# A change to a kernel

A Trainium2 kernel in raw Bass. Each change is traced through the code before it is run; then its result is given, and at the end why.

## The inputs

The reference program's inputs, by name, type and shape:

~~~text
L0_attn_x: float32 [2, 1024, 128]
L0_attn_Wq: float32 [128, 128]
L0_attn_bq: float32 [128]
L0_attn_Wk: float32 [128, 128]
L0_attn_bk: float32 [128]
L0_attn_Wv: float32 [128, 128]
L0_attn_bv: float32 [128]
L0_attn_Wm: float32 [128, 128]
L0_attn_bm: float32 [128]
L0_ffn_Wg: float32 [16, 128]
L0_ffn_We_gate: float32 [16, 64, 128]
L0_ffn_We_up: float32 [16, 64, 128]
L0_ffn_We_down: float32 [16, 128, 64]
L0_ffn_Ws_gate: float32 [256, 128]
L0_ffn_Ws_up: float32 [256, 128]
L0_ffn_Ws_down: float32 [128, 256]
L0_ffn_Wsg: float32 [1, 128]
~~~

## The kernel

This version passes the check below. Parts that the changes do not touch are left out, as marked.

~~~python
import concourse.bass as bass
from concourse import mybir
from contextlib import ExitStack
F32 = mybir.dt.float32
F32R = mybir.dt.float32r
BF16 = mybir.dt.bfloat16
U32 = mybir.dt.uint32
ALU = mybir.AluOpType
ACT = mybir.ActivationFunctionType
AX = mybir.AxisListType
P = 128
D = 128
B, S = 2, 1024
T = B * S
NT = T // P
CH = 512
TC = CH // P
NCH = T // CH
E, MH, SH = 16, 64, 256
EH = E * MH + SH
NF = EH // P
NR = E + 1
H, HS = 16, 8
SCALE = HS ** -0.5
NQ = 4
HQ = H // NQ
TB = S // P
CB = S // CH
ROWS = 9 * HS
SHIFT = ROWS
VC = HS + 1
EPS = 1e-5
BIG = -1e30
HALF0 = [(0, h, i, 0) for i in range(TC) for h in range(HQ)]
HALF1 = [(1, h, i, p) for i in range(TC) for h in range(HQ) for p in range(2)]
OLD = 5
TURNS = HALF0[:OLD] + ["max1"] + HALF0[OLD:] + HALF1[:2] + ["max0"] + HALF1[2:]
NTURN = len(TURNS)
UNITS = [(cc, j) for cc in range(CB) for j in range(TC * (cc + 1))]
NU = len(UNITS)
NN = B * NQ
def unit_shape(cc, j):
    q0 = max(CH * cc, P * j)
    return q0, CH * (cc + 1) - q0, P * j >= CH * cc
def turn_no(N, k):
    if N == NN:
        return NN * NTURN - 1
    return N * NTURN + k - (1 if N or k > OLD else 0)
def turns_at():
    def cost(turn):
        half, h, i, piece = (0, 0, 0, 0) if isinstance(turn, str) else turn
        return 150 + (CH if half > piece else (i + 1) * P)
    slots = [(u, h) for u in range(NU) for h in range(HQ)]
    share = [unit_shape(*UNITS[u])[1] + 100 for u, h in slots]
    total, all_turns = sum(share), sum(map(cost, TURNS))
    at, k, spent, time = {}, 0, 0, 0
    for slot, w in zip(slots, share):
        at[slot] = []
        time += w
        while k < NTURN and (spent + cost(TURNS[k]) / 2) * total <= time * all_turns:
            at[slot].append(k)
            spent += cost(TURNS[k])
            k += 1
    at[slots[-1]] += range(k, NTURN)
    return at
TURNS_AT = turns_at()
EARLY = TURNS.index("max0")
NPB = 3
NLAST = ((NN - 1) * NU + 1) * HQ
G_BANK, U_BANKS, C_BANK, EXTRA_BANK, Y_BANK, FRONT_BANK, SIDE_BANK = 0, (1, 2), 3, 4, 5, 6, 7
O_BANK, A_BANKS, ST_BANKS = 0, (1, 2, 3, 4), (5, 6, 7)
LAST_BANKS = (4, 6, 7, 5)
PROJ_BANKS = (1, 2, 3)
FRONT_BANK2 = 3
EARLY_KS = [k for k in range(EARLY) if k != OLD]
EARLY_TURNS = len(EARLY_KS)
def early_at():
    blocks = [(NCH - 2, 9)] + [(NCH - 1, f) for f in (0, 1, 2, 3, 4, 7, 8, 9)]
    return {(b, half): EARLY_KS[2 * i + half] for i, b in enumerate(blocks) for half in range(2)}
EARLY_AT = early_at()
TWO_FROM = 2 * 3
SECOND_Y = {(CB, 0): 0, (CB, 4): 1, (NCH - 1, 4): 2}
def st_bank(i):
    return ST_BANKS[i % len(ST_BANKS)] if i < NLAST else LAST_BANKS[(i - NLAST) % len(LAST_BANKS)]
def bank_of(a):
    if a < EARLY_TURNS:
        return FRONT_BANK if a > TWO_FROM and a % 2 else EXTRA_BANK
    return A_BANKS[a % len(A_BANKS)]
def turns_before(a):
    if a < EARLY_TURNS:
        return a - 1 if a > TWO_FROM else a
    return max(EARLY_TURNS, a - len(A_BANKS) + 1)
def macaron(nc, x_in, w_gate, w_up, w_down, w_route, Wq, bq, Wk, bk, Wv, bv, Wm, bm, out):
    ctx = ExitStack()
    with ctx:
        def sb(name, shape, dt=F32):
            return ctx.enter_context(nc.sbuf_tensor(name, shape, dt))
        def sem(name):
            return ctx.enter_context(nc.semaphore(name))
        x = sb("x", [P, NT, D])
        wgh = sb("wgh", [P, NF, P], F32R)
        wgl = sb("wgl", [P, NF, P], F32R)
        wuh = sb("wuh", [P, NF, P], F32R)
        wul = sb("wul", [P, NF, P], F32R)
# ... lines 105 to 109 left out
        wk = sb("wk", [P, P])
        wv = sb("wv", [P, P])
        wm = sb("wm", [P, P])
        bqk = sb("bqk", [P, 2])
        bqs = sb("bqs", [P, 1])
        bvc = sb("bvc", [P, 1])
        bmb = sb("bmb", [P, P])
        ident = sb("ident", [P, P])
        identb = sb("identb", [P, P], BF16)
        sel = sb("sel", [3 * NR, NF, P], BF16)
        iota_e = sb("iota_e", [P, E])
        neg_half = sb("neg_half", [P, TC])
        mask = sb("mask", [P, CH], BF16)
        st = sb("st", [P, 2, TC, 6])
        mv = sb("mv", [P, 2, TC, 2])
        ve = sb("ve", [P, 2, TC])
        rstd = sb("rstd", [P, 2, TC])
        xn = sb("xn", [P, 2, TC, D])
        xTh = sb("xTh", [P, 2, CH], F32R)
        xTl = sb("xTl", [P, 2, CH], F32R)
        xTa = sb("xTa", [P, CH])
        lgT = sb("lgT", [NR, CH])
        lg = sb("lg", [P, TC, NR])
        mx8 = sb("mx8", [P, TC, 8])
        ix8 = sb("ix8", [P, TC, 8], U32)
# ... lines 135 to 137 left out
        rw = sb("rw", [P, 3, TC])
        e1 = sb("e1", [P, TC, E])
        e2 = sb("e2", [P, TC, E])
        cf = sb("cf", [P, TC, NR])
        cr = sb("cr", [P, TC, NR])
        cp = sb("cp", [P, TC, 3, NR], BF16)
        cT = sb("cT", [3 * NR, 2, CH], BF16)
        Qs = sb("Qs", [P, NQ, CB, HQ, CH], BF16)
        Ks = sb("Ks", [P, NQ, CB, HQ, CH], BF16)
        pads = sb("pads", [P - ROWS, 2, CH], BF16)
        Vs = sb("Vs", [P, B, TB, H, VC])
        mmx = sb("mmx", [P, 2, 2, HQ, TC])
        m2 = sb("m2", [P, 2, HQ, TC, 2])
        srow = sb("srow", [HQ * TC, 2, 2, P], BF16)
        oT = sb("oT", [P, B, NQ, S])
        rec = sb("rec", [P, TC, H])
        at, atT = xn[:, 1, :, :], xTa
        pr = sb("pr", [P, NPB, HQ, CH])
        hh = sb("hh", [P, 2, CH], F32R)
        hl = sb("hl", [P, 2, CH], F32R)
        hid = pr[:].rearrange("p b h t -> p (b h) t")
        sg, su, hid_h, yT = hid[:, 0:2, :], hid[:, 2:5, :], hid[:, 5:7, :], hid[:, 7, :]
        spare0 = oT[:, 0, :, :].rearrange("p n t -> p (n t)")
        wg_in = spare0[:, 0:EH].rearrange("p (f q) -> p f q", q=P)
        wu_in = spare0[:, EH:2 * EH].rearrange("p (f q) -> p f q", q=P)
# ... lines 163 to 168 left out
        ps = ctx.enter_context(nc.psum_tensor("ps", [P, 8, CH], F32))
        parts = nc.dram_tensor("parts", [B, CB, NQ, 2, 3, HS, HQ, CH], BF16, kind="Internal").ap()
# ... lines 171 to 186 left out
        vstep = sem("vstep")
        out_stored = sem("out_stored")
        FFN_SEMS = ("ve_ready", "pow_done", "xn_ready", "xT_psum", "xTh_ready", "xTl_ready", "lgT_psum", "lgT_ready",
# ... lines 190 to 193 left out
        ffn_sems = [{n: sem(f"{n}{k}") for n in FFN_SEMS} for k in range(2)]
        bqs_ready = sem("bqs_ready")
        ve2_ready, pow2_done, xn2_ready = sem("ve2_ready"), sem("pow2_done"), sem("xn2_ready")
        xTa_psum, xTa_ready = sem("xTa_psum"), sem("xTa_ready")
        qk_psum, v_psum = sem("qk_psum"), sem("v_psum")
        qf_ready, part0_ready = sem("qf_ready"), sem("part0_ready")
        rest_ready = sem("rest_ready")
        part1_ready, part2_ready = sem("part1_ready"), sem("part2_ready")
        v_ready = sem("v_ready")
        parts_stored = sem("parts_stored")
        stack_loaded = [sem(f"stack_loaded{n}") for n in range(NQ)]
        shift_loaded = [sem(f"shift_loaded{h}") for h in range(2)]
        a_psum, a_done, max1_ready = sem("a_psum"), sem("a_done"), sem("max1_ready")
        st_psum, exp_done, p_masked, pv_done = sem("st_psum"), sem("exp_done"), sem("p_masked"), sem("pv_done")
        o_ready = sem("o_ready")
        ot_psum, at_done = sem("ot_psum"), sem("at_done")
        atT_psum, atT_ready = sem("atT_psum"), sem("atT_ready")
        mo_psum, xa_added = sem("mo_psum"), sem("xa_added")
        blk = ctx.enter_context(nc.Block())
        def ge(eng, s, v):
            if v > 0:
                eng.wait_ge(s, v)
        def xs(c):
            return x[:, c * TC:(c + 1) * TC, :]
        @blk.sync
        def _(sp):
# ... lines 220 to 232 left out
            sp.wait_ge(pads_done, 1)
            for stack, value in ((Qs, 0), (Ks, 1)):
                sp.dma_start(stack[ROWS:P, :, :, :, :].rearrange("r n c h t -> r (n c h) t"),
                             pads[:, value, :].unsqueeze(1).broadcast_to([P - ROWS, NQ * CB * HQ, CH])).then_inc(pads_loaded, 16)
            def store_parts(k):
                sp.wait_ge(part2_ready, k + 1)
                for n in range(NQ):
                    sp.dma_start(parts[k // CB, k % CB, n, :, :, :, :, :].rearrange("s a d h t -> (d h) (s a) t"),
                                 qp[k % 2][n * HQ * HS:(n + 1) * HQ * HS, :, :, :].rearrange("p s a t -> p (s a) t"))\
                        .then_inc(parts_stored, 16)
            def load_stack(b, n, chunks):
                for c in chunks:
                    def stacked(w, a0, a1):
                        return parts[b, c, n, w, a0:a1, :, :, :].rearrange("a d h t -> (a d) (h t)")
                    sp.dma_start(Ks[0:ROWS, n, c, :, :].rearrange("r h t -> r (h t)"),
                                 stacked(1, 0, 3).unsqueeze(0).broadcast_to([3, 3 * HS, HQ * CH])).then_inc(stack_loaded[n], 16)
                    for a in range(3):
                        sp.dma_start(Qs[a * 3 * HS:(a + 1) * 3 * HS, n, c, :, :].rearrange("r h t -> r (h t)"),
                                     stacked(0, a, a + 1).unsqueeze(0).broadcast_to([3, HS, HQ * CH])).then_inc(stack_loaded[n], 16)
                    if b and c == 0:
                        sp.dma_start(Qs[SHIFT:SHIFT + 2, n, :, :, :].rearrange("a c h t -> a (c h) t"),
                                     pads[0:2, 0, :].unsqueeze(1).broadcast_to([2, CB * HQ, CH])).then_inc(stack_loaded[n], 16)
            def load_shift(N, half):
                sp.wait_ge(a_done, (turn_no(N, TURNS.index("max0")) if half == 0 else turn_no(N + 1, OLD)) + 1)
                for part in range(2):
                    sp.dma_start(Qs[SHIFT + part:SHIFT + part + 1, N % NQ, half, :, :].rearrange("a h t -> a (h t)"),
                                 srow[:, half, part, :]).then_inc(shift_loaded[half], 16)
            store_parts(0)
            sp.wait_ge(parts_stored, NQ * 16)
# ... lines 262 to 286 left out
        def _(pool):
            done = [0]
            def step(ins):
                done[0] += 1
                ins.then_inc(const_step, 1)
                pool.wait_ge(const_step, done[0])
            def inv_sqrt(k, ready, done, n):
                pool.wait_ge(ready, n + 1)
                pool.tensor_tensor(rstd[:, k, :], ve[:, k, :], neg_half[:], ALU.pow).then_inc(done, 1)
            def front(s, c):
                inv_sqrt(0, s["ve_ready"], s["pow_done"], c)
            def side(c):
                inv_sqrt(1, ve2_ready, pow2_done, c)
# ... lines 300 to 304 left out
            front(s, 0)
            pool.iota(iota_e[:], pattern=[[1, E]], base=0, channel_multiplier=0, allow_small_or_imprecise_dtypes=True)\
                .then_inc(iota_done, 1)
            pool.memset(pads[:, 0, :], 0.0)
# ... lines 309 to 320 left out
            def low_h(s, g):
                if g < 0:
                    return
                pool.wait_ge(s["hh_ready"], g + 1)
                pool.tensor_tensor(hl[:, g % 2, :], hid_h[:, g % 2, :], hh[:, g % 2, :].bitcast(F32), ALU.subtract)\
                    .then_inc(s["hl_ready"], 1)
            def rest(k):
                pool.wait_ge(part0_ready, 2 * k + 2)
                pool.tensor_tensor(qr[k % 2], qf[k % 2], qp[k % 2][:, :, 0, :], ALU.subtract).then_inc(rest_ready, 1)
            def part2(k):
                pool.wait_ge(part1_ready, k + 1)
                pool.tensor_tensor(qp[k % 2][:, :, 2, :], qr[k % 2], qp[k % 2][:, :, 1, :], ALU.subtract).then_inc(part2_ready, 1)
            for c in range(NCH):
                for f in range(NF):
                    if c and f == 6:
                        side(c - 1)
                    low_h(s, c * NF + f - 2)
                    if f == 0 and c + 1 < NCH:
                        front(s, c + 1)
                    if c == 0 and f == 3:
                        pool.memset(Vs[:], 1.0).then_inc(vpads_done, 1)
                    if c == 0 and f == 6:
                        step(pool.memset(mask[:], 0.0))
                        last = mask[:, CH - P:CH]
                        pool.affine_select(out=last, in_=last, compare_op=ALU.is_ge, fill=BIG, base=0,
                                           pattern=[[-1, P]], channel_multiplier=1).then_inc(mask_done, 1)
            low_h(s, NCH * NF - 2)
            low_h(s, NCH * NF - 1)
            side(NCH - 1)
            rest(NCH - 2)
            part2(NCH - 2)
            rest(NCH - 1)
            part2(NCH - 1)
            for U in range(NN * NU):
                cc, j = UNITS[U % NU]
                if unit_shape(cc, j)[2]:
                    pool.wait_ge(exp_done, (U + 1) * HQ)
                    v = pr[:, U % NPB, :, 0:P]
                    pool.affine_select(out=v, in_=v, compare_op=ALU.is_ge, fill=0.0, base=0,
                                       pattern=[[0, HQ], [1, P]], channel_multiplier=-1).then_inc(p_masked, 1)
                if U == (NN - 1) * NU + 4:
                    front(ffn_sems[1], 0)
            s = ffn_sems[1]
            for c in range(NCH):
                for f in range(NF):
                    if f == 0 and c + 1 < NCH:
                        front(s, c + 1)
                    low_h(s, c * NF + f - 2)
# ... lines 369 to 371 left out
        def _(act):
            class Ffn:
                def __init__(self, s):
                    self.s = s
                def silu(self, c, f):
                    s, g = self.s, c * NF + f
                    act.wait_ge(s["g_psum"], g + 1)
                    ge(act, s["su_done"], g - 1)
                    act.activation(sg[:, f % 2, :], ps[:, G_BANK, :], ACT.Silu).then_inc(s["sg_ready"], 1)
                def evac_xT(self, c, bank=FRONT_BANK):
                    act.wait_ge(self.s["xT_psum"], c + 1)
                    act.activation(xTh[:, c % 2, :], ps[:, bank, :], ACT.Copy).then_inc(self.s["xTh_ready"], 1)
                def evac_lgT(self, c, bank=FRONT_BANK):
                    act.wait_ge(self.s["lgT_psum"], c + 1)
                    act.activation(lgT[:], ps[0:NR, bank, :], ACT.Copy).then_inc(self.s["lgT_ready"], 1)
                def tanh(self, c):
                    act.wait_ge(self.s["dz_ready"], c + 1)
                    act.activation(th[:], dz[:], ACT.Tanh, scale=0.5).then_inc(self.s["th_ready"], 1)
                def evac_cT(self, c, bank=FRONT_BANK):
                    act.wait_ge(self.s["cT_psum"], c + 1)
                    act.activation(cT[:, c % 2, :], ps[0:3 * NR, bank, 0:CH // 2].bitcast(BF16), ACT.Copy)\
                        .then_inc(self.s["cT_ready"], 1)
                def high_h(self, g):
                    if g < 0:
                        return
                    act.wait_ge(self.s["h_ready"], g + 1)
                    ge(act, self.s["h_used"], g - 1)
                    act.activation(hh[:, g % 2, :], hid_h[:, g % 2, :], ACT.Copy).then_inc(self.s["hh_ready"], 1)
                def evac_y(self, c):
                    act.wait_ge(self.s["h_used"], (c + 1) * NF)
                    ge(act, self.s["yb_psum"], c)
                    act.activation(yT, ps[:, Y_BANK, :], ACT.Copy).then_inc(self.s["yT_ready"], 1)
                def run(self, before, after, weights_out=False):
                    for c in range(NCH):
                        for f in range(NF):
                            if c and f == 3:
                                self.evac_y(c - 1)
                            if c + 1 < NCH:
                                if f == 3:
                                    self.evac_xT(c + 1)
                                if f == 5:
                                    self.evac_lgT(c + 1)
                            before(c, f)
                            if c or f:
                                self.silu(c, f)
                            if f == 1 and (c or not weights_out):
                                self.evac_cT(c)
                            self.high_h(c * NF + f - 2)
                            after(c, f)
                            if f == 7 and c + 1 < NCH:
                                self.tanh(c + 1)
                    self.high_h(NCH * NF - 2)
                    self.high_h(NCH * NF - 1)
                    self.evac_y(NCH - 1)
            def evac_xTa(k, bank=SIDE_BANK):
                act.wait_ge(xTa_psum, k + 1)
                ge(act, v_psum, k)
                act.activation(xTa[:], ps[:, bank, :], ACT.Copy).then_inc(xTa_ready, 1)
            def evac_qk(k, s):
                act.wait_ge(qk_psum, 2 * k + s + 1)
                ge(act, part2_ready, k - 1)
                bias, scale = (bqs[:, 0:1], SCALE) if s == 0 else (bqk[:, 1:2], 1.0)
                act.activation(qf[k % 2][:, s, :], ps[:, SIDE_BANK, :], ACT.Identity, bias=bias, scale=scale).then_inc(qf_ready, 1)
            def evac_v(k):
                act.wait_ge(v_psum, k + 1)
                j = (k % CB) * TC
                if k == 0:
                    act.wait_ge(vpads_done, 1)
                act.activation(Vs[:, k // CB, j:j + TC, :, 0:HS],
                               ps[:, SIDE_BANK, :].rearrange("p (t h d) -> p t h d", h=H, d=HS), ACT.Copy).then_inc(v_ready, 1)
            def part0(k, s):
                act.wait_ge(qf_ready, 2 * k + s + 1)
                ge(act, parts_stored, (k - 1) * NQ * 16)
                act.activation(qp[k % 2][:, s, 0, :], qf[k % 2][:, s, :], ACT.Copy).then_inc(part0_ready, 1)
            def part1(k):
                act.wait_ge(rest_ready, k + 1)
                act.activation(qp[k % 2][:, :, 1, :], qr[k % 2], ACT.Copy).then_inc(part1_ready, 1)
# ... lines 449 to 466 left out
            def evac_o(K):
                N, cc = K // 2, K % 2
                act.wait_ge(pv_done, N * NU + (TC if cc == 0 else NU))
                if K == 0:
                    act.wait_ge(parts_stored, NCH * NQ * 16)
                act.activation(oT[:, N // NQ, N % NQ, cc * CH:(cc + 1) * CH], ps[:, O_BANK, :], ACT.Copy)\
                    .then_inc(o_ready, 1)
            def evac_atT(k, bank):
                act.wait_ge(atT_psum, k + 1)
                ge(act, mo_psum, k)
                act.activation(atT[:], ps[:, bank, :], ACT.Identity, bias=bvc[:, 0:1]).then_inc(atT_ready, 1)
            def side1(c, f):
                if f == 7 and c < CB:
                    evac_atT(CB + c, SIDE_BANK)
            def high(w, src, loaded):
                act.wait_ge(loaded, 16)
                act.activation(w, src, ACT.Copy).then_inc(high_parts, 1)
# ... lines 484 to 538 left out
        def _(pe):
            class Ffn:
                def __init__(self, s):
                    self.s = s
                def product(self, dst, high, low, c):
                    pe.matmul(dst, high, xTh[:, c % 2, :], start=True, stop=False)
                    pe.matmul(dst, high, xTl[:, c % 2, :], start=False, stop=False)
                    return pe.matmul(dst, low, xTh[:, c % 2, :], start=False, stop=True)
                def turn_x(self, c, bank=FRONT_BANK):
                    pe.wait_ge(self.s["xn_ready"], c + 1)
                    for t in range(TC):
                        ins = pe.transpose(ps[:, bank, t * P:(t + 1) * P], xn[:, 0, t, :], ident[:])
                    ins.then_inc(self.s["xT_psum"], 1)
                def logits(self, c, bank=FRONT_BANK):
                    pe.wait_ge(self.s["xTl_ready"], c + 1)
                    self.product(ps[0:NR, bank, :], wrh[:], wrl[:], c).then_inc(self.s["lgT_psum"], 1)
                def turn_logits(self, c, bank=FRONT_BANK):
                    pe.wait_ge(self.s["lgT_ready"], c + 1)
                    for t in range(TC):
                        ins = pe.transpose(ps[:, bank, t * NR:(t + 1) * NR], lgT[:, t * P:(t + 1) * P], ident[0:NR, 0:NR])
                    ins.then_inc(self.s["lg_psum"], 1)
                def turn_weights(self, c, bank=FRONT_BANK):
                    pe.wait_ge(self.s["cp_ready"], c + 1)
                    for t in range(TC):
                        ins = pe.transpose(ps[0:3 * NR, bank, 0:CH // 2].bitcast(BF16)[:, t * P:(t + 1) * P],
                                           cp[:, t, :, :].rearrange("p a r -> p (a r)"), identb[:])
                    ins.then_inc(self.s["cT_psum"], 1)
                def up(self, c, f, between=lambda: None):
                    s, g = self.s, c * NF + f
                    ge(pe, s["sg_ready"], g)
                    self.product(ps[:, G_BANK, :], wgh[:, f, :], wgl[:, f, :], c).then_inc(s["g_psum"], 1)
                    between()
                    ge(pe, s["su_done"], g - 1)
                    self.product(ps[:, U_BANKS[f % 2], :], wuh[:, f, :], wul[:, f, :], c).then_inc(s["u_psum"], 1)
# ... lines 573 to 595 left out
                def turn_y(self, c, bank=SIDE_BANK):
                    pe.wait_ge(self.s["yT_ready"], c + 1)
                    for t in range(TC):
                        ins = pe.transpose(ps[:, bank, t * P:(t + 1) * P], yT[:, t * P:(t + 1) * P], ident[:])
                    ins.then_inc(self.s["yb_psum"], 1)
                def run(self, early, after, weights_turned=False):
                    for c in range(NCH):
                        for f in range(NF):
                            early(c, f, 0)
                            if f == 1 and (c or not weights_turned):
                                self.up(c, f, lambda: self.turn_weights(c))
                            elif c or f:
                                self.up(c, f)
                            early(c, f, 1)
                            self.weights(c * NF + f - 1)
                            self.down(c * NF + f - 3)
                            if c + 1 < NCH:
                                if f == 2:
                                    self.turn_x(c + 1)
                                if f == 4:
                                    self.logits(c + 1)
                                if f == 5:
                                    self.turn_logits(c + 1)
                            after(c, f)
                    self.weights(NCH * NF - 1)
                    for g in range(NCH * NF - 3, NCH * NF):
                        self.down(g)
                        after(NCH, g - NCH * NF)
            first, second = Ffn(ffn_sems[0]), Ffn(ffn_sems[1])
            def turn_xa(k, bank=SIDE_BANK):
                pe.wait_ge(xn2_ready, k + 1)
                for t in range(TC):
                    ins = pe.transpose(ps[:, bank, t * P:(t + 1) * P], xn[:, 1, t, :], ident[:])
                ins.then_inc(xTa_psum, 1)
            def project_qk(k, s):
                if s == 0:
                    pe.wait_ge(xTa_ready, k + 1)
                else:
                    pe.wait_ge(qf_ready, 2 * k + 1)
                pe.matmul(ps[:, SIDE_BANK, :], (wq, wk)[s][:], xTa[:], start=True, stop=True).then_inc(qk_psum, 1)
            def project_v(k):
                pe.wait_ge(qf_ready, 2 * k + 2)
                for t in range(TC):
                    ins = pe.matmul(ps[:, SIDE_BANK, t * P:(t + 1) * P], xTa[:, t * P:(t + 1) * P], wv[:],
                                    start=True, stop=True)
                ins.then_inc(v_psum, 1)
            def side0(c, f):
                if c == NCH:
                    if f == -3:
                        pe.wait_ge(first.s["h_ready"], NCH * NF)
                        a_turn(0, EARLY)
                        a_turn(0, EARLY + 1)
                    else:
                        a_turn(0, EARLY + 4 + f)
                    return
                if c >= 2:
                    if f == 0:
                        project_qk(c - 2, 1)
                    if f == 1:
                        project_v(c - 2)
                if c >= 1:
                    if f == 4:
                        ge(pe, v_ready, c - 1)
                        first.turn_y(c - 1)
                    if f == 8:
                        turn_xa(c - 1)
                    if f == 9:
                        project_qk(c - 1, 0)
            def a_turn(N, k):
                n, a = N % NQ, turn_no(N, k)
                if k == 0:
                    pe.wait_ge(stack_loaded[n], (4 if N == 0 else 8 if N < NQ else 17) * 16)
                    if N == 0:
                        pe.wait_ge(pads_loaded, 2 * 16)
                if N == 0 and TURNS[k] == HALF1[0]:
                    pe.wait_ge(stack_loaded[0], 8 * 16)
                bank, turn = bank_of(a), TURNS[k]
                ge(pe, a_done, turns_before(a))
                if turn == "max0" or turn == "max1":
                    if turn == "max0":
                        half, M = 0, N
                        pe.wait_ge(a_done, turn_no(N, TURNS.index(HALF0[-1])) + 1)
                    else:
                        half, M = 1, N - 1
                        pe.wait_ge(max1_ready, M + 1)
                    pe.transpose(ps[0:HQ * TC, bank, 0:P],
                                 mmx[:, M % 2, half, :, :].rearrange("p h i -> p (h i)"), ident[:]).then_inc(a_psum, 1)
                    return
                half, h, i, piece = turn
                w = CH if half > piece else (i + 1) * P
                pe.matmul(ps[:, bank, 0:w], Qs[:, n, half, h, i * P:(i + 1) * P], Ks[:, n, piece, h, 0:w],
                          start=True, stop=True).then_inc(a_psum, 1)
            def early(c, f, half):
                if ((c, f), half) in EARLY_AT:
                    a_turn(0, EARLY_AT[(c, f), half])
            def scores_t(U, h):
                N, (cc, j) = U // NU, UNITS[U % NU]
                n, i = N % NQ, U * HQ + h
                ge(pe, exp_done, i + 1 - len(ST_BANKS if i < NLAST else LAST_BANKS))
                if h == 0 and j == 0:
                    pe.wait_ge(shift_loaded[cc], (N + 1) * 2 * 16)
                w = unit_shape(cc, j)[1]
                if i == NLAST:
                    pe.wait_ge(a_done, turn_no(NN, OLD) + 1)
                pe.matmul(ps[:, st_bank(i), 0:w],
                          Ks[:, n, j // TC, h, (j % TC) * P:(j % TC + 1) * P],
                          Qs[:, n, cc, h, CH - w:CH], start=True, stop=True).then_inc(st_psum, 1)
            def pv(U):
                N, (cc, j) = U // NU, UNITS[U % NU]
                q0, w, diag = unit_shape(cc, j)
                pe.wait_ge(exp_done, (U + 1) * HQ)
                if diag:
                    pe.wait_ge(p_masked, N * TB + j + 1)
                if j == 0:
                    ge(pe, o_ready, 2 * N + cc)
                for h in range(HQ):
                    ins = pe.matmul(ps[32 * h:32 * h + VC, O_BANK, CH - w:CH], Vs[:, N // NQ, j, (N % NQ) * HQ + h, :],
                                    pr[:, U % NPB, h, 0:w], start=j == 0, stop=j == TC * (cc + 1) - 1,
                                    tile_position=(0, 32 * h))
                ins.then_inc(pv_done, 1)
            def turn_o(k, i, bank):
                for n in range(NQ):
                    t0 = (k % CB) * CH + i * P
                    ins = pe.transpose(ps[:, bank, n * P:(n + 1) * P], oT[:, k // CB, n, t0:t0 + P], ident[:])
                ins.then_inc(ot_psum, 1)
            def turn_at(k, bank):
                pe.wait_ge(at_done, (k + 1) * TC)
                for t in range(TC):
                    ins = pe.transpose(ps[:, bank, t * P:(t + 1) * P], at[:, t, :], ident[:])
                ins.then_inc(atT_psum, 1)
            def project_out(k, bank):
                pe.wait_ge(atT_ready, k + 1)
                for t in range(TC):
                    ins = pe.matmul(ps[:, bank, t * P:(t + 1) * P], atT[:, t * P:(t + 1) * P], wm[:], start=True, stop=True)
                ins.then_inc(mo_psum, 1)
            def side1(c, f):
                if c == NCH:
                    return
                k = CB + c
                if c < CB:
                    if f == 0:
                        pe.wait_ge(o_ready, 2 * NN)
                        ge(pe, xa_added, k if c else 0)
                        turn_o(k, 0, SIDE_BANK)
                        turn_o(k, 1, EXTRA_BANK)
                    if f in (2, 4):
                        pe.wait_ge(at_done, k * TC + f - 1)
# ... lines 743 to 747 left out
                if (c, f) in SECOND_Y:
                    if c == CB:
                        pe.wait_ge(xa_added, NCH)
                    ge(pe, second.s["y_added"], SECOND_Y[c, f])
                    second.turn_y(SECOND_Y[c, f])
            pe.wait_ge(ident_done, 1)
            first.turn_x(0)
            pe.wait_ge(wrl_ready, 1)
            first.logits(0)
            first.turn_logits(0)
            pe.wait_ge(low_parts, 2)
            first.up(0, 0)
            pe.wait_ge(sel_done, 1)
            pe.wait_ge(attn_w_loaded, 8 * 16)
            first.run(early, side0)
            first.turn_y(NCH - 1, FRONT_BANK)
            for k in range(EARLY + 4, NTURN):
                a_turn(0, k)
                if k == EARLY + 4:
                    project_qk(NCH - 2, 1)
                if k == EARLY + 6:
                    project_v(NCH - 2)
                if k == EARLY + 11:
                    turn_xa(NCH - 1, FRONT_BANK)
                if k == EARLY + 14:
                    pe.wait_ge(v_ready, NCH - 1)
                    project_qk(NCH - 1, 0)
                if k == EARLY + 17:
                    project_qk(NCH - 1, 1)
                if k == EARLY + 20:
                    project_v(NCH - 1)
            pe.wait_ge(v_ready, NCH)
            for U in range(NN * NU):
                N, u = U // NU, U % NU
                for h in range(HQ):
                    scores_t(U, h)
                    for k in TURNS_AT[u, h]:
                        if N + 1 < NN or k == OLD:
                            a_turn(N + 1, k)
                if U:
                    pv(U - 1)
                if N == NN - 1:
                    k = 0 if u < TC else 1
                    if u in (0, TC):
                        if k == 1:
                            pe.wait_ge(xa_added, 1)
                        for i in range(3):
                            turn_o(k, i, PROJ_BANKS[i])
                    if u in (1, TC + 1):
                        pe.wait_ge(at_done, k * TC + 1)
                        turn_o(k, 3, PROJ_BANKS[0])
                    if u in (2, TC + 2):
                        turn_at(k, PROJ_BANKS[1])
                    if u in (3, TC + 3):
                        project_out(k, PROJ_BANKS[0])
                    if u == 5:
                        pe.wait_ge(at_done, TC + 3)
# ... lines 805 to 807 left out
                    if u == 8:
                        second.turn_logits(0, FRONT_BANK2)
            pv(NN * NU - 1)
            second.turn_weights(0, FRONT_BANK2)
            pe.wait_ge(xa_added, 2)
            pe.wait_ge(o_ready, 2 * NN)
            second.up(0, 0)
            second.run(lambda c, f, half: None, side1, weights_turned=True)
            pe.wait_ge(second.s["y_added"], NCH - 1)
            second.turn_y(NCH - 1)
        @blk.vector
        def _(dve):
            steps = [0]
            def step(ins):
                steps[0] += 1
                ins.then_inc(vstep, 1)
                dve.wait_ge(vstep, steps[0])
            def statistics(k, c, ready):
# ... lines 826 to 830 left out
                step(ins)
                dve.tensor_scalar(ve[:, k, :], mv[:, k, :, 1], EPS, None, ALU.add).then_inc(ready, 1)
            def normalise_x(k, c, done, xn_ready):
                dve.wait_ge(done, c + 1)
                for t in range(TC):
                    ins = dve.tensor_scalar(xn[:, k, t, :], x[:, c * TC + t, :], mv[:, k, t, 0:1], rstd[:, k, t:t + 1],
                                            ALU.subtract, ALU.mult)
                ins.then_inc(xn_ready, 1)
            class Ffn:
                def __init__(self, s):
                    self.s = s
                def stats(self, c):
                    statistics(0, c, self.s["ve_ready"])
                def norm(self, c):
                    ge(dve, self.s["xT_psum"], c)
                    normalise_x(0, c, self.s["pow_done"], self.s["xn_ready"])
                def low_xT(self, c, bank=FRONT_BANK):
                    dve.wait_ge(self.s["xTh_ready"], c + 1)
                    dve.tensor_tensor(xTl[:, c % 2, :], ps[:, bank, :], xTh[:, c % 2, :].bitcast(F32), ALU.subtract)\
                        .then_inc(self.s["xTl_ready"], 1)
                def route(self, c, bank=FRONT_BANK):
                    s = self.s
                    dve.wait_ge(s["lg_psum"], c + 1)
# ... lines 854 to 882 left out
                def times_u(self, g):
                    s, f = self.s, g % NF
                    dve.wait_ge(s["sg_ready"], g + 1)
                    dve.wait_ge(s["u_psum"], g + 1)
                    ge(dve, s["h_ready"], g - 2)
                    dve.tensor_tensor(su[:, g % 3, :], ps[:, U_BANKS[f % 2], :], sg[:, f % 2, :], ALU.mult).then_inc(s["su_done"], 1)
# ... lines 889 to 896 left out
                def add_y(self, c, bank=SIDE_BANK):
                    dve.wait_ge(self.s["yb_psum"], c + 1)
                    dve.tensor_tensor(xs(c), ps[:, bank, :].rearrange("p (t d) -> p t d", d=D), xs(c), ALU.add)\
                        .then_inc(self.s["y_added"], 1)
                def run(self, early, after, stats_ahead=False):
                    for c in range(NCH):
                        for f in range(NF):
                            early(c, f, 0)
                            self.times_u(c * NF + f)
                            early(c, f, 1)
                            self.times_c(c * NF + f - 1)
                            if c + 1 < NCH:
                                if f == 3:
                                    self.low_xT(c + 1)
                                if f == 6:
                                    self.route(c + 1)
                                if f == 7:
                                    self.experts(c + 1)
                                if f == 8:
                                    self.weigh(c + 1)
                            after(c, f)
                            if f == 0 and c + 1 < NCH and not stats_ahead:
                                self.stats(c + 1)
                            if f == (0 if stats_ahead else 1) and c + 1 < NCH:
                                self.norm(c + 1)
                            if f == 9 and c + 2 < NCH and stats_ahead:
                                self.stats(c + 2)
                    self.times_c(NCH * NF - 1)
            first, second = Ffn(ffn_sems[0]), Ffn(ffn_sems[1])
            def stats_a(k):
                dve.wait_ge(first.s["y_added"], k + 1)
                statistics(1, k, ve2_ready)
            def norm_a(k):
                ge(dve, xTa_psum, k)
                normalise_x(1, k, pow2_done, xn2_ready)
            def rest(k):
                dve.wait_ge(part0_ready, 2 * k + 2)
                dve.tensor_tensor(qr[k % 2], qf[k % 2], qp[k % 2][:, :, 0, :], ALU.subtract).then_inc(rest_ready, 1)
            def part2(k):
                dve.wait_ge(part1_ready, k + 1)
                dve.tensor_tensor(qp[k % 2][:, :, 2, :], qr[k % 2], qp[k % 2][:, :, 1, :], ALU.subtract).then_inc(part2_ready, 1)
            def side0(c, f):
                if c >= 1:
                    if f == 5:
                        first.add_y(c - 1)
                        stats_a(c - 1)
                    if f == 7:
                        norm_a(c - 1)
                if c >= 2:
                    if f == 2:
                        rest(c - 2)
                    if f == 4:
                        part2(c - 2)
            def early(c, f, half):
                if ((c, f), half) in EARLY_AT:
                    a_turn(0, EARLY_AT[(c, f), half])
            def a_turn(N, k):
                a = turn_no(N, k)
                dve.wait_ge(a_psum, a + 1)
                bank, turn = bank_of(a), TURNS[k]
                if turn == "max0" or turn == "max1":
                    half = int(turn[3])
                    ge(dve, shift_loaded[half], (N - half) * 2 * 16)
                    step(dve.tensor_scalar(srow[:, half, 0, :], ps[0:HQ * TC, bank, 0:P], -1.0, None, ALU.mult))
                    dve.scalar_tensor_tensor(out=srow[:, half, 1, :], in0=ps[0:HQ * TC, bank, 0:P], scalar=-1.0,
                                             in1=srow[:, half, 0, :], op0=ALU.mult, op1=ALU.subtract).then_inc(a_done, 1)
                    return
                half, h, i, piece = turn
                dst = m2[:, N % 2, h, i, piece:piece + 1] if half else mmx[:, N % 2, 0, h, i:i + 1]
                if half > piece:
                    dve.reduce_max(dst, ps[:, bank, :], AX.X).then_inc(a_done, 1)
                else:
                    w = (i + 1) * P
                    dve.tensor_tensor_reduce(out=ps[:, bank, 0:w], in0=ps[:, bank, 0:w], in1=mask[:, CH - w:CH], scale=1.0,
                                             scalar=-3e38, op0=ALU.add, op1=ALU.max, accum_out=dst).then_inc(a_done, 1)
                if k == NTURN - 1:
                    dve.wait_ge(a_done, a + 1)
                    dve.tensor_tensor(mmx[:, N % 2, 1, :, :], m2[:, N % 2, :, :, 0], m2[:, N % 2, :, :, 1],
                                      ALU.max).then_inc(max1_ready, 1)
            def normalise(k, i, bank):
                dve.wait_ge(ot_psum, k * TC + i + 1)
                heads = ps[:, bank, :].rearrange("p (h v) -> p h v", v=32)
                step(dve.reciprocal(rec[:, i, :], heads[:, :, HS]))
                if i == 0:
                    ge(dve, atT_psum, k)
                dve.tensor_tensor(at[:, i, :].rearrange("p (h d) -> p h d", d=HS), heads[:, :, 0:HS],
                                  rec[:, i, :].unsqueeze(2).broadcast_to([P, H, HS]), ALU.mult).then_inc(at_done, 1)
            def add_out(k, bank):
                dve.wait_ge(mo_psum, k + 1)
                dve.tensor_tensor(xs(k), ps[:, bank, :].rearrange("p (t d) -> p t d", d=D), xs(k), ALU.add).then_inc(xa_added, 1)
            def side1(c, f):
                if c < CB:
                    if f == 1:
                        normalise(CB + c, 0, SIDE_BANK)
                        normalise(CB + c, 1, EXTRA_BANK)
                    if f in (3, 5):
                        normalise(CB + c, (f + 1) // 2, SIDE_BANK)
# ... lines 994 to 998 left out
            def low(n, w, src, high):
                dve.wait_ge(high_parts, n)
                dve.tensor_tensor(w, src, high.bitcast(F32), ALU.subtract).then_inc(low_parts, 1)
# ... lines 1002 to 1006 left out
            first.low_xT(0)
            low(2, wgl[:], wg_in, wgh[:])
            low(3, wul[:], wu_in, wuh[:])
            dve.wait_ge(iota_done, 1)
            first.route(0)
            first.experts(0)
            first.weigh(0)
            dve.wait_ge(x_rest_loaded, 16)
            dve.wait_ge(attn_w_loaded, 8 * 16)
            first.run(early, side0)
            for k in range(EARLY, NTURN):
                a_turn(0, k)
                if k == EARLY + 4:
                    first.add_y(NCH - 1, FRONT_BANK)
                    stats_a(NCH - 1)
                if k == EARLY + 8:
                    norm_a(NCH - 1)
            for N in range(1, NN):
                for k in range(NTURN):
                    a_turn(N, k)
            a_turn(NN, OLD)
            for c in range(NCH):
                ins = dve.tensor_tensor(xs(c), xs(c), bmb[:].unsqueeze(1).broadcast_to([P, TC, D]), ALU.add)
            step(ins)
            for i in range(TC):
                normalise(0, i, PROJ_BANKS[i % 3])
            add_out(0, PROJ_BANKS[0])
            dve.wait_ge(xa_added, 1)
# ... lines 1035 to 1045 left out
            second.stats(1)
            second.run(lambda c, f, half: None, side1, stats_ahead=True)
            second.add_y(NCH - 1)
_OUT = ("out_dram", (B, S, D))
def kernel(**inputs):
# ... lines 1051 to 1069 left out
    args = [nc.dram_tensor(n, v.shape, mybir.dt.from_np(v.dtype), kind="ExternalInput").ap() for n, v in arrays.items()]
    args.append(nc.dram_tensor(_OUT[0], (T, D), F32, kind="ExternalOutput").ap())
# ... lines 1072 to 1075 left out
~~~

## The check

Each version is built for the chip and then run in the instruction-level simulator with its race detector on. The run must end, and the outputs must be finite and agree with the reference within bounds. A version can fail by a data race, a semaphore race, a deadlock, NaN or inf, wrong values, a read of memory that it has not written, or a refusal by the build. The simulator fills memory that was never written with NaN and refuses most reads of bytes that still belong to an earlier tile.

## Change 1, to the kernel above

~~~diff
--- before.py
+++ after.py
@@ -31,10 +31,10 @@
 VC = HS + 1
 EPS = 1e-5
 BIG = -1e30
-HALF0 = [(0, h, i, 0) for i in range(TC) for h in range(HQ)]
-HALF1 = [(1, h, i, p) for i in range(TC) for h in range(HQ) for p in range(2)]
+HALF0 = [(0, h, i) for i in range(TC) for h in range(HQ)]
+HALF1 = [(1, h, i) for i in range(TC) for h in range(HQ)]
 OLD = 5
-TURNS = HALF0[:OLD] + ["max1"] + HALF0[OLD:] + HALF1[:2] + ["max0"] + HALF1[2:]
+TURNS = HALF0[:OLD] + ["max1"] + HALF0[OLD:] + HALF1[:1] + ["max0"] + HALF1[1:]
 NTURN = len(TURNS)
 UNITS = [(cc, j) for cc in range(CB) for j in range(TC * (cc + 1))]
 NU = len(UNITS)
@@ -48,8 +48,8 @@
     return N * NTURN + k - (1 if N or k > OLD else 0)
 def turns_at():
     def cost(turn):
-        half, h, i, piece = (0, 0, 0, 0) if isinstance(turn, str) else turn
-        return 150 + (CH if half > piece else (i + 1) * P)
+        half, h, i = (0, 0, 0) if isinstance(turn, str) else turn
+        return 150 + half * CH + (i + 1) * P
     slots = [(u, h) for u in range(NU) for h in range(HQ)]
     share = [unit_shape(*UNITS[u])[1] + 100 for u, h in slots]
     total, all_turns = sum(share), sum(map(cost, TURNS))
@@ -64,7 +64,7 @@
     at[slots[-1]] += range(k, NTURN)
     return at
 TURNS_AT = turns_at()
-EARLY = TURNS.index("max0")
+EARLY = TURNS.index(HALF1[0])
 NPB = 3
 NLAST = ((NN - 1) * NU + 1) * HQ
 G_BANK, U_BANKS, C_BANK, EXTRA_BANK, Y_BANK, FRONT_BANK, SIDE_BANK = 0, (1, 2), 3, 4, 5, 6, 7
@@ -75,21 +75,29 @@
 EARLY_KS = [k for k in range(EARLY) if k != OLD]
 EARLY_TURNS = len(EARLY_KS)
 def early_at():
-    blocks = [(NCH - 2, 9)] + [(NCH - 1, f) for f in (0, 1, 2, 3, 4, 7, 8, 9)]
+    blocks = [(NCH - 2, 9)] + [(NCH - 1, f) for f in (0, 1, 2, 3, 4, 7, 8)]
     return {(b, half): EARLY_KS[2 * i + half] for i, b in enumerate(blocks) for half in range(2)}
 EARLY_AT = early_at()
 TWO_FROM = 2 * 3
 SECOND_Y = {(CB, 0): 0, (CB, 4): 1, (NCH - 1, 4): 2}
 def st_bank(i):
     return ST_BANKS[i % len(ST_BANKS)] if i < NLAST else LAST_BANKS[(i - NLAST) % len(LAST_BANKS)]
-def bank_of(a):
-    if a < EARLY_TURNS:
-        return FRONT_BANK if a > TWO_FROM and a % 2 else EXTRA_BANK
-    return A_BANKS[a % len(A_BANKS)]
-def turns_before(a):
-    if a < EARLY_TURNS:
-        return a - 1 if a > TWO_FROM else a
-    return max(EARLY_TURNS, a - len(A_BANKS) + 1)
+def place_turns():
+    bank = [FRONT_BANK if a > TWO_FROM and a % 2 else EXTRA_BANK for a in range(EARLY_TURNS)]
+    before = [a - 1 if a > TWO_FROM else a for a in range(EARLY_TURNS)]
+    turns = [TURNS[k] for N in range(NN) for k in range(NTURN) if N or k != OLD] + [TURNS[OLD]]
+    at, read = 0, [EARLY_TURNS] * len(A_BANKS)
+    for a in range(EARLY_TURNS, len(turns)):
+        two = turns[a] in HALF1
+        at += two and at % 2
+        taken = [(at + b) % len(A_BANKS) for b in range(2 if two else 1)]
+        bank.append(A_BANKS[taken[0]])
+        before.append(max(read[b] for b in taken))
+        for b in taken:
+            read[b] = a + 1
+        at += len(taken)
+    return bank, before
+BANK_OF, TURNS_BEFORE = place_turns()
 def macaron(nc, x_in, w_gate, w_up, w_down, w_route, Wq, bq, Wk, bk, Wv, bv, Wm, bm, out):
     ctx = ExitStack()
     with ctx:
@@ -119,7 +127,7 @@
         sel = sb("sel", [3 * NR, NF, P], BF16)
         iota_e = sb("iota_e", [P, E])
         neg_half = sb("neg_half", [P, TC])
-        mask = sb("mask", [P, CH], BF16)
+        mask = sb("mask", [P, 2 * CH], BF16)
         st = sb("st", [P, 2, TC, 6])
         mv = sb("mv", [P, 2, TC, 2])
         ve = sb("ve", [P, 2, TC])
@@ -147,7 +155,6 @@
         pads = sb("pads", [P - ROWS, 2, CH], BF16)
         Vs = sb("Vs", [P, B, TB, H, VC])
         mmx = sb("mmx", [P, 2, 2, HQ, TC])
-        m2 = sb("m2", [P, 2, HQ, TC, 2])
         srow = sb("srow", [HQ * TC, 2, 2, P], BF16)
         oT = sb("oT", [P, B, NQ, S])
         rec = sb("rec", [P, TC, H])
@@ -203,7 +210,7 @@
         parts_stored = sem("parts_stored")
         stack_loaded = [sem(f"stack_loaded{n}") for n in range(NQ)]
         shift_loaded = [sem(f"shift_loaded{h}") for h in range(2)]
-        a_psum, a_done, max1_ready = sem("a_psum"), sem("a_done"), sem("max1_ready")
+        a_psum, a_done = sem("a_psum"), sem("a_done")
         st_psum, exp_done, p_masked, pv_done = sem("st_psum"), sem("exp_done"), sem("p_masked"), sem("pv_done")
         o_ready = sem("o_ready")
         ot_psum, at_done = sem("ot_psum"), sem("at_done")
@@ -341,7 +348,7 @@
                         pool.memset(Vs[:], 1.0).then_inc(vpads_done, 1)
                     if c == 0 and f == 6:
                         step(pool.memset(mask[:], 0.0))
-                        last = mask[:, CH - P:CH]
+                        last = mask[:, 2 * CH - P:2 * CH]
                         pool.affine_select(out=last, in_=last, compare_op=ALU.is_ge, fill=BIG, base=0,
                                            pattern=[[-1, P]], channel_multiplier=1).then_inc(mask_done, 1)
             low_h(s, NCH * NF - 2)
@@ -645,8 +652,8 @@
                         pe.wait_ge(first.s["h_ready"], NCH * NF)
                         a_turn(0, EARLY)
                         a_turn(0, EARLY + 1)
-                    else:
-                        a_turn(0, EARLY + 4 + f)
+                    if f == -2:
+                        a_turn(0, EARLY + 2)
                     return
                 if c >= 2:
                     if f == 0:
@@ -669,22 +676,24 @@
                         pe.wait_ge(pads_loaded, 2 * 16)
                 if N == 0 and TURNS[k] == HALF1[0]:
                     pe.wait_ge(stack_loaded[0], 8 * 16)
-                bank, turn = bank_of(a), TURNS[k]
-                ge(pe, a_done, turns_before(a))
+                bank, turn = BANK_OF[a], TURNS[k]
+                ge(pe, a_done, TURNS_BEFORE[a])
                 if turn == "max0" or turn == "max1":
                     if turn == "max0":
                         half, M = 0, N
                         pe.wait_ge(a_done, turn_no(N, TURNS.index(HALF0[-1])) + 1)
                     else:
                         half, M = 1, N - 1
-                        pe.wait_ge(max1_ready, M + 1)
+                        pe.wait_ge(a_done, turn_no(M, NTURN - 1) + 1)
                     pe.transpose(ps[0:HQ * TC, bank, 0:P],
                                  mmx[:, M % 2, half, :, :].rearrange("p h i -> p (h i)"), ident[:]).then_inc(a_psum, 1)
                     return
-                half, h, i, piece = turn
-                w = CH if half > piece else (i + 1) * P
-                pe.matmul(ps[:, bank, 0:w], Qs[:, n, half, h, i * P:(i + 1) * P], Ks[:, n, piece, h, 0:w],
-                          start=True, stop=True).then_inc(a_psum, 1)
+                half, h, i = turn
+                for piece in range(half + 1):
+                    w = CH if half > piece else (i + 1) * P
+                    ins = pe.matmul(ps[:, bank + piece, 0:w], Qs[:, n, half, h, i * P:(i + 1) * P], Ks[:, n, piece, h, 0:w],
+                                    start=True, stop=True)
+                ins.then_inc(a_psum, 1)
             def early(c, f, half):
                 if ((c, f), half) in EARLY_AT:
                     a_turn(0, EARLY_AT[(c, f), half])
@@ -761,20 +770,20 @@
             pe.wait_ge(attn_w_loaded, 8 * 16)
             first.run(early, side0)
             first.turn_y(NCH - 1, FRONT_BANK)
-            for k in range(EARLY + 4, NTURN):
+            for k in range(EARLY + 3, NTURN):
                 a_turn(0, k)
+                if k == EARLY + 3:
+                    project_qk(NCH - 2, 1)
                 if k == EARLY + 4:
-                    project_qk(NCH - 2, 1)
+                    project_v(NCH - 2)
                 if k == EARLY + 6:
-                    project_v(NCH - 2)
-                if k == EARLY + 11:
                     turn_xa(NCH - 1, FRONT_BANK)
-                if k == EARLY + 14:
+                if k == EARLY + 8:
                     pe.wait_ge(v_ready, NCH - 1)
                     project_qk(NCH - 1, 0)
-                if k == EARLY + 17:
+                if k == EARLY + 9:
                     project_qk(NCH - 1, 1)
-                if k == EARLY + 20:
+                if k == EARLY + 11:
                     project_v(NCH - 1)
             pe.wait_ge(v_ready, NCH)
             for U in range(NN * NU):
@@ -953,7 +962,7 @@
             def a_turn(N, k):
                 a = turn_no(N, k)
                 dve.wait_ge(a_psum, a + 1)
-                bank, turn = bank_of(a), TURNS[k]
+                bank, turn = BANK_OF[a], TURNS[k]
                 if turn == "max0" or turn == "max1":
                     half = int(turn[3])
                     ge(dve, shift_loaded[half], (N - half) * 2 * 16)
@@ -961,18 +970,11 @@
                     dve.scalar_tensor_tensor(out=srow[:, half, 1, :], in0=ps[0:HQ * TC, bank, 0:P], scalar=-1.0,
                                              in1=srow[:, half, 0, :], op0=ALU.mult, op1=ALU.subtract).then_inc(a_done, 1)
                     return
-                half, h, i, piece = turn
-                dst = m2[:, N % 2, h, i, piece:piece + 1] if half else mmx[:, N % 2, 0, h, i:i + 1]
-                if half > piece:
-                    dve.reduce_max(dst, ps[:, bank, :], AX.X).then_inc(a_done, 1)
-                else:
-                    w = (i + 1) * P
-                    dve.tensor_tensor_reduce(out=ps[:, bank, 0:w], in0=ps[:, bank, 0:w], in1=mask[:, CH - w:CH], scale=1.0,
-                                             scalar=-3e38, op0=ALU.add, op1=ALU.max, accum_out=dst).then_inc(a_done, 1)
-                if k == NTURN - 1:
-                    dve.wait_ge(a_done, a + 1)
-                    dve.tensor_tensor(mmx[:, N % 2, 1, :, :], m2[:, N % 2, :, :, 0], m2[:, N % 2, :, :, 1],
-                                      ALU.max).then_inc(max1_ready, 1)
+                half, h, i = turn
+                w = half * CH + (i + 1) * P
+                scores = ps[:, bank:bank + half + 1, :].rearrange("p b t -> p (b t)")[:, 0:w]
+                dve.tensor_tensor_reduce(out=scores, in0=scores, in1=mask[:, 2 * CH - w:2 * CH], scale=1.0, scalar=-3e38,
+                                         op0=ALU.add, op1=ALU.max, accum_out=mmx[:, N % 2, half, h, i:i + 1]).then_inc(a_done, 1)
             def normalise(k, i, bank):
                 dve.wait_ge(ot_psum, k * TC + i + 1)
                 heads = ps[:, bank, :].rearrange("p (h v) -> p h v", v=32)
@@ -1016,10 +1018,10 @@
             first.run(early, side0)
             for k in range(EARLY, NTURN):
                 a_turn(0, k)
-                if k == EARLY + 4:
+                if k == EARLY + 2:
                     first.add_y(NCH - 1, FRONT_BANK)
                     stats_a(NCH - 1)
-                if k == EARLY + 8:
+                if k == EARLY + 4:
                     norm_a(NCH - 1)
             for N in range(1, NN):
                 for k in range(NTURN):
~~~

### Trace

1. Hunks in diff order.
- Turn list: `HALF1` loses its piece index, and `max0` follows one `HALF1` turn. `turn_no` and the `a_done` targets for N of 1 or more move with `NTURN`.
- `cost`: one half-1 turn costs both pieces; this feeds `TURNS_AT`.
- `EARLY` becomes the index of `HALF1[0]`; `early_at` drops block (3, 9).
- `place_turns` replaces `bank_of` and `turns_before`; PSUM banks 1 to 4, 6.
- `mask` doubles to `[P, 2 * CH]`; `m2` and `max1_ready` go; the affine_select moves to the last 128 columns.
- PE `side0` tail, `a_turn` with two matmuls into `bank` and `bank + 1`, and the projection slots in the drain loop.
- DVE `a_turn`: one `tensor_tensor_reduce` over up to two banks; `add_y` and `norm_a` move to `EARLY + 2` and `EARLY + 4`.

2. Counts. TC = HQ = 4, so `HALF0` and `HALF1` have 16 turns each. `TURNS` is 5 + max1 + 11 + 1 + max0 + 15 = 34. `HALF1[0]` is k = 17, max0 is 18. `EARLY` = 17 and `EARLY_KS` has 16 entries; 8 blocks times 2 halves use exactly 16. `turn_no(0, 17)` = 16, `turn_no(0, 33)` = 32, `turn_no(1, 0)` = 33, and `turn_no(8, OLD)` = 271. The list in `place_turns` has 33 + 7 * 34 + 1 = 272 entries, so every index exists. DVE makes 272 increments of `a_done`, matching the wait `turn_no(NN, OLD) + 1`.

3. Is the new operand legal and complete? Piece 0 fills 512 columns of `bank`, piece 1 fills (i + 1) * 128 of `bank + 1`; `"p b t -> p (b t)"` gives w = 512 + (i + 1) * 128 contiguous columns, all written. Each matmul stays in one bank. The Trainium skill says one instruction may read several PSUM banks. Of the inputs only in0 is in PSUM; in1 is SBUF. The output is fp32. The mask slice of w columns ends at 1024, so zeros cover earlier keys and the triangle covers the diagonal block. `accum_out` lands in `mmx[:, N % 2, half, h, i:i + 1]`, every entry of which is written once per N. `ins.then_inc(a_psum, 1)` rides on the second matmul; matmuls complete in program order, per the skill's TensorE page, so piece 0 is covered.

4. Does removing `max1_ready` lose an order? PE now waits `a_done >= turn_no(M, NTURN - 1) + 1`. For M = 0 that is 33, for M = 7 it is 271: all maxima of M are then written. `mmx` parity reuse is gated by DVE's `a_psum` waits, later than the transpose. That closes.

5. Handover from the FFN. a = 16 takes banks 1, 2 behind `pe.wait_ge(first.s["h_ready"], NCH * NF)`. The U products feed the h products, so the last h means both U banks were read. It also waits `a_done` 16, which frees banks 4 and 6 of early turns. a = 17 (max0) takes bank 3; a = 18 aligns to banks 1, 2 and waits 17; a = 19 takes 3, 4 and waits 18. `turn_y(NCH - 1, FRONT_BANK)` follows the wait for 16, after early turn 15 in bank 6.

6. Drain order. PE issues turns 17, 18, 19 in `side0`, then `turn_y`, then k = 20 onward. DVE does 17, 18, 19, then `add_y`, so `yb_psum` 4 is reachable. `norm_a` follows k = 21; PE's `turn_xa` follows k = 23. PE's order qk(2,1), v(2), turn_xa(3), qk(3,0), qk(3,1), v(3) is the earlier order, each behind its own `xn2_ready`, `qf_ready`, `xTa_ready` or `v_ready` wait. No cycle appears.

7. Does max1 of N still come before the scores that need it? `share` sums to 23232, the costs to 7520 + 15712 + 556 = 23788. The limits after the four slots of u = 0 are about 627, 1253, 1880, 2507. Midpoints of k = 0 to 6 are 139, 417, 695, 973, 1315, 1657, 1999. Slot 0 takes k 0, 1; slot 1 takes 2, 3; slot 2 takes 4 and 5. So OLD is issued at (u = 0, h = 2), before u = 4, and for N + 1 = 8 before i = NLAST at u = 1. No deadlock there.

8. Which banks do the last turns take? By hand, `at` starts at 0. In N = 0: HALF1[0] leaves 2, max0 leaves 3, HALF1[1] aligns to 4, and fifteen pairs leave 34. In N = 1: five HALF0 leave 39, max1 leaves 40, eleven HALF0 leave 51, alignment and HALF1[0] leave 54, max0 leaves 55, alignment and fifteen pairs leave 86. Each later N adds 52, which is 0 mod 4. After N = 7, `at` = 34 + 7 * 52 = 398. The final `TURNS[OLD]`, a = 271, takes 398 % 4 = 2, hence `A_BANKS[2]` = bank 3. In the earlier version it was a = 8 * 50 - 1 = 399, and 399 % 4 = 3 gave bank 4.

9. Who touches bank 3 next? At N = 7, u = 0, PE issues `a_turn(8, 5)` after h = 2: a transpose into `ps[0:16, 3, 0:128]`. Then it issues `scores_t(84, 3)`, `pv(83)`, and, under `if u in (0, TC)` with k = 0, `turn_o(k, i, PROJ_BANKS[i])` for i = 0, 1, 2. `PROJ_BANKS[2]` is 3, and the write covers all 512 columns and 128 partitions.

DVE reads that bank twice for srow, first in the `step(dve.tensor_scalar(srow...` line, then in `scalar_tensor_tensor`, which increments `a_done` to 272.

10. Is the overwrite ordered after those reads? PE's only wait for 272 is `if i == NLAST: pe.wait_ge(a_done, turn_no(NN, OLD) + 1)`, with i = NLAST first at u = 1, h = 0. That lies after the `turn_o` calls. The wait inside `a_turn(8, 5)` is for 271, before this read. `scores_t(84, 3)` waits only `exp_done` for an earlier exponent; `pv(83)` waits `exp_done` and `p_masked`, about N = 6 units. `turn_o` has no wait, and `if k == 1` guards only the second round. None of those exponents depends on srow of N = 7, half 1, whose consumer is `shift_loaded[1]` at u = 4. So nothing orders PE's write of bank 3 behind DVE's reads. Banks 1 and 2 are safe, since 271 covers their last turns.

11. The TensorE write and VectorE reads share bank 3, quadrant 0, and the same bytes. The skill's PSUM page makes same-bank access by two engines an error and asks for a semaphore guard. Besides the collision, the shift row could be taken from transposed outputs, but that depends on timing; the missing order does not.

12. Weighed: masks, counts, early banks and drain all close. The unguarded reuse of bank 3 by `turn_o(0, 2, 3)` against the last max1 is present on every schedule, late in attention. The forecast is a data race on PSUM bank 3, ahead of any wrong value.

Verdict before the run: it fails with a data race (chance of passing: 4 in 100).

### Result

The version failed with a data race.

~~~text
PsumBankConflict: PSUM bank conflict (core 0): PE WRITE(ps) and the earlier DVE READ(ps) both use PSUM bank 3, partitions 0-31, and nothing orders them: the earlier instruction is DVE instruction #838 and engine PE is only synchronized with DVE instructions through #837.
Prior Instruction I-6987 : DVE TensorScalarPtr wait:S[shift_loaded1]>=224 out=[dt.bfloat16@srow_set+256:[[512, 16], [1, 128]]] in=[dt.float32@ps_set+1536:[[4096, 16], [1, 128]], -1] op0=AluOpType.mult reverse0=False op1=AluOpType.bypass reverse1=False apply_transpose=False is_tensor_scalar_addr=False is_scalar_tensor_tensor=False is_tensor_tensor_scan=False negate_second_output=False  update:S[vstep]++1
Current Instruction I-4782 :  PE Matmult out=[dt.float32@ps_set+1536:[[4096, 128], [1, 128]]] in=[dt.float32@ident_set:[[128, 128], [1, 128]], dt.float32@oT_set+256:[[8192, 128], [1, 128]]] start_tensor_calc=True stop_tensor_calc=True is_transpose=True tile_size=(128, 128) tile_position=(0, 0) 
~~~

## Trying a fix

Steps 8 to 10 found it: I-6987, DVE #838, is the first srow read of `a_turn(NN, OLD)` in bank 3; I-4782 is the unguarded `turn_o(0, 2, 3)`. PE must see `a_done` 272 before those transposes; waiting there covers both reads and keeps the two-bank rotation.

~~~diff
--- before.py
+++ after.py
@@ -801,4 +801,6 @@
                         if k == 1:
                             pe.wait_ge(xa_added, 1)
+                        else:
+                            pe.wait_ge(a_done, turn_no(NN, OLD) + 1)
                         for i in range(3):
                             turn_o(k, i, PROJ_BANKS[i])
~~~

The 272nd `a_done` comes from the second srow operation, which follows the first through `step`, so both reads precede `turn_o`. DVE needs only the already issued max1 transpose and `shift_loaded[1]` at 224, neither of which depends on `turn_o`, so no cycle appears. Banks 1 and 2 were already released at 271. The remaining risk is a later fault hidden by this one, in left-out lines or in the second network's handover. Chance of passing: 90 in 100.

The patched version passed the check.

The pass confirms the forecast: both srow reads now come before `turn_o`, and no deadlock or hidden second fault appeared in the simulator; the patched version was not run on a chip. It cures the fault and keeps the two-bank turns. Only `turn_o(0, 2, 3)` needed the wait, so the patch gives up any overlap of the transposes into banks 1 and 2 with those reads. The later wait at `i == NLAST` is now redundant.

## Why change 1 failed

Where another engine has read a PSUM bank, the same quadrants may be written again only after its last read is complete, and the writing engine must stand behind a wait (or a barrier) that covers that read, at the write or at an earlier point of its program. Before the change the final `max1` was turn 399 in bank 4, whose next user, `st_bank(NLAST)`, stood behind `turn_no(NN, OLD) + 1`. `turn_o` met banks last read by turns 396 to 398, already behind `max1_ready`.

A chip would be exposed too, by the Trainium skill's PSUM page: an overlap in time raises `PSUM_COLLISION`, with wrong data read.

The trace in hindsight. The forecast was right. Steps 8 to 10 decided it, and they hold. Recounted and agreed: 272 turns, shares 23232, costs 23788, `OLD` at u = 0, h = 2. Step 5 rests partly on the left-out `times_c`: it takes the last `h_ready` to mean that the U banks were read, and does not take up `C_BANK`, also bank 3, before turn 17. The patched version's pass settles, for the simulator, the doubts of steps 3 to 7: the two-bank reduce, the dropped `max1_ready`, the handover and the drain order.

To carry over. When a change recounts a rotation of PSUM banks, work out which turn holds each bank last and check that the bank's next user stands behind a wait that covers that turn's last read, since a guard placed for the old bank does not move with it.
